# Sharing the fp16 high-part cast of the FFN loop between the vector and scalar engines

A Trainium2 kernel in raw Bass, reviewed for correctness before it was run.

## The reference

~~~python
import numpy as np
import jax
import jax.numpy as jnp
def _softmax(x, axis=-1):
    return jax.nn.softmax(x, axis=axis)
def _gelu(x):
    return jax.nn.gelu(x, approximate=True)
def _silu(x):
    return jax.nn.silu(x)
def _sigmoid(x):
    return jax.nn.sigmoid(x)
def _layernorm(x, axis=-1, eps=1e-05):
    m = jnp.mean(x, axis=axis, keepdims=True)
    v = jnp.var(x, axis=axis, keepdims=True)
    return (x - m) / jnp.sqrt(v + eps)
def _scatter_add(tgt, idx, src, axis=0):
    return tgt.at[idx].add(src)
def _segment_sum(src, seg, n):
    return jax.ops.segment_sum(src, seg, n)
kernel_name = 'mk_gnn_ffn_d1_gnn_r32_e7085c'
def setup_inputs(seed: int=0):
    np.random.seed(seed)
    _w = jnp.asarray
    def _rec_inputs():
        import jax
        import jax.numpy as jnp
        _gk = jax.random.key(seed)
        x = -0.0002117 + 1 * jax.random.normal(jax.random.fold_in(_gk, 1), (3125, 256), jnp.float32)
        src = jax.random.randint(jax.random.fold_in(_gk, 2), (50000,), 0, 3125, jnp.int32)
        dst = jnp.minimum((3125 * jax.random.uniform(jax.random.fold_in(_gk, 3), (50000,)) ** 2.0).astype(jnp.int32), 99999)
        _o = jnp.argsort(dst, stable=True)
        src = src[_o]
        dst = dst[_o]
        edge_weight = jax.random.uniform(jax.random.fold_in(_gk, 12), (50000,), jnp.float32, 0.0, 0.999999)
        return (x, src, dst, edge_weight)
    x, src, dst, edge_weight = _rec_inputs()
    def _L0_gnn_setup():
        import jax, jax.numpy as jnp
        import numpy as np
        N = 3125
        E = 50000
        IN_FEATS = 256
        OUT_FEATS = 256
        EPS_WSUM = 1e-08
        EPS_NORM = 1e-12
        key = jax.random.key(seed)
        k1, k2, k3, k4, k5 = jax.random.split(key, 5)
        x = jax.random.normal(k1, (N, IN_FEATS), dtype=jnp.float32)
        edge_index = jax.random.randint(k2, (2, E), 0, N, dtype=jnp.int64)
        edge_weight = jax.random.uniform(k3, (E,), dtype=jnp.float32)
        lim = float(np.sqrt(6.0 / (IN_FEATS + OUT_FEATS)) * np.sqrt(2.0))
        W_self = jax.random.uniform(k4, (OUT_FEATS, IN_FEATS), dtype=jnp.float32, minval=-lim, maxval=lim)
        W_neigh = jax.random.uniform(k5, (OUT_FEATS, IN_FEATS), dtype=jnp.float32, minval=-lim, maxval=lim)
        bias = jnp.zeros((OUT_FEATS,), dtype=jnp.float32)
        return {'x': x, 'edge_index': edge_index, 'edge_weight': edge_weight, 'W_self': W_self, 'W_neigh': W_neigh, 'bias': bias}
    _L0_gnn_all = _L0_gnn_setup()
    _L0_gnn_in = {k: v for k, v in _L0_gnn_all.items() if k in ('W_self', 'W_neigh', 'bias')}
    del _L0_gnn_all
    def _L0_ffn_setup():
        import jax, jax.numpy as jnp
        import numpy as np
        C = 256
        EPS = 1e-05
        N_ITERS = 30
        def _layernorm(x, w, bias):
            mu = jnp.mean(x, axis=-1, keepdims=True)
            var = jnp.mean(jnp.square(x - mu), axis=-1, keepdims=True)
            return (x - mu) * jax.lax.rsqrt(var + EPS) * w + bias
        key = jax.random.key(seed)
        kx, kw, kb, klw, klb = jax.random.split(key, 5)
        x = jax.random.normal(kx, (8, 64, C), dtype=jnp.float32)
        bound = 1.0 / np.sqrt(C)
        W = jax.random.uniform(kw, (C, C), minval=-bound, maxval=bound, dtype=jnp.float32)
        b = jax.random.uniform(kb, (C,), minval=-bound, maxval=bound, dtype=jnp.float32)
        ln_w = jnp.ones((C,), dtype=jnp.float32)
        ln_b = jnp.zeros((C,), dtype=jnp.float32)
        return {'x': x, 'ln_w': ln_w, 'ln_b': ln_b, 'W': W, 'b': b}
    _L0_ffn_all = _L0_ffn_setup()
    _L0_ffn_in = {k: v for k, v in _L0_ffn_all.items() if k in ('ln_w', 'ln_b', 'W', 'b')}
    del _L0_ffn_all
    return {'x': x, 'src': src, 'dst': dst, 'edge_weight': edge_weight, 'L0_gnn_W_self': _L0_gnn_in['W_self'], 'L0_gnn_W_neigh': _L0_gnn_in['W_neigh'], 'L0_gnn_bias': _L0_gnn_in['bias'], 'L0_ffn_ln_w': _L0_ffn_in['ln_w'], 'L0_ffn_ln_b': _L0_ffn_in['ln_b'], 'L0_ffn_W': _L0_ffn_in['W'], 'L0_ffn_b': _L0_ffn_in['b']}
def reference(x, src, dst, edge_weight, L0_gnn_W_self, L0_gnn_W_neigh, L0_gnn_bias, L0_ffn_ln_w, L0_ffn_ln_b, L0_ffn_W, L0_ffn_b):
    import jax
    import jax.numpy as jnp
    def _L0_gnn_ref(x, edge_index, edge_weight, W_self, W_neigh, bias):
        import jax, jax.numpy as jnp
        import numpy as np
        N = 3125
        E = 50000
        IN_FEATS = 256
        OUT_FEATS = 256
        EPS_WSUM = 1e-08
        EPS_NORM = 1e-12
        row, col = (edge_index[0], edge_index[1])
        weighted = x[row] * edge_weight[:, None]
        num = jax.ops.segment_sum(weighted, col, num_segments=N)
        wsum = jax.ops.segment_sum(edge_weight, col, num_segments=N)
        wsum = jnp.maximum(wsum, EPS_WSUM)
        neigh = num / wsum[:, None]
        out = x @ W_self.T + neigh @ W_neigh.T + bias
        nrm = jnp.maximum(jnp.linalg.norm(out, axis=-1, keepdims=True), EPS_NORM)
        return out / nrm
    def _L0_ffn_ref(x, ln_w, ln_b, W, b):
        import jax, jax.numpy as jnp
        import numpy as np
        C = 256
        EPS = 1e-05
        N_ITERS = 30
        def _layernorm(x, w, bias):
            mu = jnp.mean(x, axis=-1, keepdims=True)
            var = jnp.mean(jnp.square(x - mu), axis=-1, keepdims=True)
            return (x - mu) * jax.lax.rsqrt(var + EPS) * w + bias
        def step(h, _):
            h = h + 0.01 * jnp.tanh(h)
            h = h * jax.nn.sigmoid(h)
            h = _layernorm(h, ln_w, ln_b)
            h = jnp.einsum('bsc,dc->bsd', h, W) + b
            return (h, None)
        x, _ = jax.lax.scan(step, x, None, length=N_ITERS)
        return x
    edge_index = jnp.stack([src, dst])
    x = x + _L0_gnn_ref(_layernorm(x, axis=-1), edge_index, edge_weight, L0_gnn_W_self, L0_gnn_W_neigh, L0_gnn_bias)
    x = x + _L0_ffn_ref(_layernorm(x, axis=-1)[None], L0_ffn_ln_w, L0_ffn_ln_b, L0_ffn_W, L0_ffn_b)[0]
    return x
_drawn_inputs = setup_inputs
def setup_inputs(seed=0):
    import zlib
    import numpy as np
    out = dict(_drawn_inputs(seed))
    spreads = {'L0_gnn_bias': (0.0, 0.732), 'L0_ffn_ln_w': (1.0, 0.2), 'L0_ffn_ln_b': (0.0, 0.1)}
    factors = {}
    for name, (base, spread) in spreads.items():
        noise = np.random.default_rng([zlib.crc32(name.encode()), seed]).standard_normal(out[name].shape)
        drawn = base * np.exp(spread * noise) if base else spread * noise
        out[name] = jnp.asarray(drawn.astype(out[name].dtype))
    for name, factor in factors.items():
        out[name] = (out[name] * factor).astype(out[name].dtype)
    return out
~~~

## The kernel before

This version passed the check below.

~~~python
from contextlib import ExitStack
import concourse.bass as bass
from concourse import mybir
F32 = mybir.dt.float32
F16 = mybir.dt.float16
I32 = mybir.dt.int32
ALU = mybir.AluOpType
ACT = mybir.ActivationFunctionType
AX_X = mybir.AxisListType.X
def gnn_ffn_kernel(nc, x, src, dst, edge_weight, w_self, w_neigh, gnn_bias, ln_w, ln_b, w_ffn, b_ffn, out):
    N, C = x.shape
    E = src.shape[0]
    STEPS = 30
    LN_EPS = 1e-5
    EPS_WSUM = 1e-8
    EPS_NORM = 1e-12
    Y_SCALE = 100.0
    P = 125
    NT = N // P
    PT = 128
    KC = C // 128
    GT = 5
    NG = NT // GT
    W = 64
    W_SHIFT = 6
    EG = 256
    RQ = 98
    GROUPS = 2 * RQ
    LAST = E - (GROUPS - 1) * EG
    SPAN = N + W
    RING = 28
    RG = RING // 2
    SEG = 4
    SEGS = RING // SEG
    BODIES = GROUPS // RG
    assert N == NT * P and NT == NG * GT and C == 256 and 0 < LAST <= EG and E >= EG
    assert NT * KC * P <= RING * C and GROUPS % RG == 0 and RING % SEG == 0 and 1 << W_SHIFT == W
    ln1_dram = nc.dram_tensor("ln1_scratch", [N, C], F32, kind="Internal").ap()
    with ExitStack() as ctx:
        def sb(name, shape, dt=F32):
            return ctx.enter_context(nc.sbuf_tensor(name, shape, dt))
        def sem(name):
            return ctx.enter_context(nc.semaphore(name))
        x_sb = sb("x_sb", [P, NT, C])
        y_sb = sb("y_sb", [P, NT, C])
        work = sb("work", [P, NT, C])
        gath = sb("gath", [128, RING, C])
        hT = gath[:, :, :].rearrange("p r c -> p (r c)").bitcast(F16)[:, 0:NT * KC * 2 * PT].rearrange(
            "p (t k s n) -> p t k s n", t=NT, k=KC, s=2)[:, :, :, :, 0:P]
        lnT = sb("lnT", [128, 2, KC, P])
        numT = sb("numT", [128, KC + 1, SPAN])
        h16 = numT[0:P, :, :].rearrange("p a c -> p (a c)").bitcast(F16)[:, 0:NT * 2 * C].rearrange(
            "p (s t c) -> p s t c", t=NT, s=2)
        iota_f = sb("iota_f", [128, SPAN])
        small_i = sb("small_i", [128, 2, EG], I32)
        rows_w = sb("rows_w", [128, 2, EG])
        rows_d = sb("rows_d", [128, 2, EG])
        rows_s = sb("rows_s", [128, 2, EG])
        src_i = sb("src_i", [128, 2, EG], I32)
        tab_cols = sb("tab_cols", [128, 4])
        tab_max = sb("tab_max", [128, 2])
        tab_int = sb("tab_int", [128, 2], I32)
        tab = sb("tab", [1, GROUPS, 2], I32)
        dstT = sb("dstT", [128, GROUPS + 1, 2])
        wT = sb("wT", [128, GROUPS + 1, 2])
        srcT = sb("srcT", [128, GROUPS * 2 + RING], I32)
        idx = sb("idx", [128, RING], I32)
        onehot = sb("onehot", [128, 2, 2, W])
        ident = sb("ident", [128, 128])
        ident16 = sb("ident16", [128, 128], F16)
        ones = sb("ones", [128, 128])
        w_raw = sb("w_raw", [128, 3, KC, C])
        w_fold = sb("w_fold", [128, KC, C])
        wT_all = sb("wT_all", [128, 4, KC, C])
        w16 = sb("w16", [128, 2, KC, C], F16)
        rowmean = sb("rowmean", [128, KC])
        lnw_bc = sb("lnw_bc", [128, C])
        bias_bc = sb("bias_bc", [P, C])
        bff_bc = sb("bff_bc", [P, C])
        lnb_col = sb("lnb_col", [128, KC])
        lnb_mat = sb("lnb_mat", [128, KC, P])
        st = sb("st", [P, NT, 6])
        mv = sb("mv", [P, NT, 2])
        rstd = sb("rstd", [P, NT])
        ssq = sb("ssq", [P, NT])
        sd = sb("sd", [P, NT])
        mhalf = sb("mhalf", [P, GT])
        var_step = sb("var_step", [P, NG, 4, GT])
        ZB = 5
        psA = ctx.enter_context(nc.psum_tensor("psA", [128, 3, 512], F32))
        psB = ctx.enter_context(nc.psum_tensor("psB", [128, ZB, 512], F32))
        s_dst = sem("dst_loaded")
        s_src = sem("src_loaded")
        s_wts = sem("edge_weights_loaded")
        s_x = [sem(f"x_loaded_{g}") for g in range(NG)]
        s_par = sem("parameters_loaded")
        s_ident = sem("ident_made")
        s_cst = sem("constants_made")
        s_dve = sem("vector_chain")
        s_act = sem("scalar_chain")
        s_tabT = sem("table_transposed")
        s_tabE = sem("table_evicted")
        s_stat0 = sem("x_stats_ready")
        s_ln1 = sem("ln1_made")
        s_ln1w = sem("ln1_in_dram")
        s_wTt = sem("weights_transposed")
        s_wTe = sem("weights_evicted")
        s_fold = sem("weights_folded")
        s_bff = sem("ffn_bias_product")
        s_xT = sem("ln1_transposed")
        s_xTe = sem("ln1T_evicted")
        s_self = sem("self_product")
        s_selfe = sem("self_evicted")
        s_idx = sem("indices_ready")
        s_g = [sem(f"gathered_{r}") for r in range(RING)]
        s_oh = sem("onehot_ready")
        s_go = sem("gathers_go")
        s_win = sem("window_product")
        s_num = sem("window_added")
        s_pad = sem("padding_made")
        s_xoh = sem("extra_onehot_ready")
        s_xwin = sem("extra_window_product")
        s_xnum = sem("extra_window_added")
        s_neigh = sem("neigh_ready")
        s_np = sem("neigh_product")
        s_gsum = sem("gnn_row_summed")
        s_ss = sem("row_squares_summed")
        s_var = sem("x_variance_ready")
        s_sd = sem("deviation_ready")
        s_rec = sem("x_rstd_ready")
        s_y = sem("rows_ready")
        s_tanh = sem("tanh_ready")
        s_u = sem("u_ready")
        s_silu = sem("silu_ready")
        s_w16 = sem("split_weights_ready")
        s_hi = sem("high_part_ready")
        s_lo = sem("low_part_ready")
        s_bn = sem("stats_ready")
        s_rstd = sem("rstd_ready")
        s_dev = sem("variance_chain")
        s_vare = sem("variance_ready")
        s_pool = sem("pool_chain")
        s_hT = sem("h_transposed")
        s_hTe = sem("hT_evicted")
        s_z = sem("ffn_product")
        s_res = sem("result_ready")
        s_out = sem("out_written")
        block = ctx.enter_context(nc.Block())
        x_dram = x.rearrange("(t p) c -> p t c", p=P)
        ln1_out = ln1_dram.rearrange("(t p) c -> p t c", p=P)
        out_dram = out.rearrange("(t p) c -> p t c", p=P)
        psT = psA[:, :, :].rearrange("p b c -> p (b c)").bitcast(F16).rearrange("p (m n) -> p m n", n=PT)
        PAIRS = [(0, 2), (2, 4), (4, 5)]
        NP = len(PAIRS)
        HI_ON_ACT = ()
        U_ON_POOL = ()
        K_END = STEPS * NG
        LAG = 4
        def rows_of(g):
            return slice(g * GT, (g + 1) * GT)
        def z_bank(g, n):
            return (g * NP + n) % ZB
        def before(k, g, d, start, end):
            if end and g - d >= 0:
                return None
            if start and g - d < 0:
                return None
            return k - d, (g - d) % NG
        def ffn_slots(eng, slot):
            for g in range(NG):
                slot(g, g, True, False)
            with eng.Fori(1, STEPS) as it:
                for g in range(NG):
                    slot(it * NG + g, g, False, False)
            for g in range(LAG):
                slot(K_END + g, g, False, True)
        def load_edges(eng, table, tile, s):
            full = table[0:RQ * EG].rearrange("(r k) -> r k", k=EG)
            eng.dma_start(tile[0:RQ, 0, :], full).then_inc(s, 16)
            rest = table[RQ * EG:(GROUPS - 1) * EG].rearrange("(r k) -> r k", k=EG)
            eng.dma_start(tile[0:RQ - 1, 1, :], rest).then_inc(s, 16)
            tail = table[(GROUPS - 1) * EG:E].rearrange("(a k) -> a k", a=1)
            eng.dma_start(tile[RQ - 1:RQ, 1, 0:LAST], tail).then_inc(s, 16)
        def fill_edges(eng, table, tile, s):
            fill = table[E - (EG - LAST):E].rearrange("(a k) -> a k", a=1)
            eng.dma_start(tile[RQ - 1:RQ, 1, LAST:EG], fill).then_inc(s, 16)
        @block.sync
        def _(sp):
            load_edges(sp, dst, small_i, s_dst)
            fill_edges(sp, dst, small_i, s_dst)
            for g in range(NG):
                sp.dma_start(x_sb[:, g * GT:(g + 1) * GT, :], x_dram[:, g * GT:(g + 1) * GT, :]).then_inc(s_x[g], 16)
            for m, w in enumerate((w_self, w_neigh, w_ffn)):
                sp.dma_start(w_raw[:, m, :, :], w.rearrange("(k p) c -> p k c", p=128)).then_inc(s_par, 16)
            sp.dma_start(lnw_bc[:], ln_w.rearrange("(a c) -> a c", a=1).broadcast_to([128, C])).then_inc(s_par, 16)
            sp.dma_start(bias_bc[:], gnn_bias.rearrange("(a c) -> a c", a=1).broadcast_to([P, C])).then_inc(s_par, 16)
            sp.dma_start(bff_bc[:], b_ffn.rearrange("(a c) -> a c", a=1).broadcast_to([P, C])).then_inc(s_par, 16)
            sp.dma_start(lnb_col[:], ln_b.rearrange("(k p) -> p k", p=128), allow_slow_non_contiguous=True).then_inc(s_par, 16)
            for g in range(NG):
                sp.wait_ge(s_ln1, (g + 1) * GT)
                sp.dma_start(ln1_out[:, g * GT:(g + 1) * GT, :], work[:, g * GT:(g + 1) * GT, :]).then_inc(s_ln1w, 16)
            for g in range(NG):
                sp.wait_ge(s_res, g + 1)
                sp.dma_start(out_dram[:, g * GT:(g + 1) * GT, :], y_sb[:, g * GT:(g + 1) * GT, :]).then_inc(s_out, 16)
            sp.wait_ge(s_out, 16 * NG)
            sp.wait_ge(s_ln1w, 16 * NG)
        @block.gpsimd
        def _(pool):
            nc.gpsimd.memset(ident[:], 0.0).then_inc(s_pool, 1)
            pool.wait_ge(s_pool, 1)
            nc.gpsimd.affine_select(out=ident[:], in_=ident[:], compare_op=ALU.not_equal, fill=1.0, base=0,
                                    pattern=[[-1, 128]], channel_multiplier=1).then_inc(s_ident, 1)
            nc.gpsimd.memset(ones[:], 1.0).then_inc(s_cst, 1)
            nc.gpsimd.iota(iota_f[:], pattern=[[1, SPAN]], base=0, channel_multiplier=0,
                           allow_small_or_imprecise_dtypes=True).then_inc(s_cst, 1)
            nc.gpsimd.memset(mhalf[:], -0.5).then_inc(s_cst, 1)
            nc.gpsimd.memset(numT[:], 0.0).then_inc(s_num, 1)
            pool.wait_ge(s_ln1w, 16 * NG)
            with pool.Fori(0, BODIES) as i:
                for seg in range(SEGS):
                    pool.wait_ge(s_idx, i * SEGS + (seg + 1))
                    pool.sem_inc(s_go, 1)
                    for r in range(seg * SEG, (seg + 1) * SEG):
                        nc.gpsimd.indirect_dma_start(
                            out=gath[:, r, :], out_offset=None, in_=ln1_dram[:, :],
                            in_offset=bass.IndirectOffsetOnAxis(ap=idx[:, r:r + 1], axis=0)).then_inc(s_g[r], 16)
            def low_part(k, g):
                pool.wait_ge(s_hi, k + 1)
                nc.gpsimd.tensor_tensor(h16[:, 1, rows_of(g), :], work[:, rows_of(g), :], h16[:, 0, rows_of(g), :],
                                        ALU.subtract).then_inc(s_lo, 1)
            def sum_u(k, g):
                if g in U_ON_POOL:
                    pool.wait_ge(s_tanh, k + 1)
                    nc.gpsimd.tensor_tensor(work[:, rows_of(g), :], work[:, rows_of(g), :], y_sb[:, rows_of(g), :],
                                            ALU.add).then_inc(s_u, 1)
            def rstd_of(k, g):
                pool.wait_ge(s_vare, k + 1)
                nc.gpsimd.tensor_tensor(rstd[:, rows_of(g)], var_step[:, g, 3, :], mhalf[:, :], ALU.pow).then_inc(s_rstd, 1)
            def slot(k, g, start, end):
                if not end:
                    sum_u(k, g)
                if b := before(k, g, 1, start, end):
                    low_part(*b)
                if b := before(k, g, 2, start, end):
                    rstd_of(*b)
            pool.wait_ge(s_cst, 3)
            pool.wait_ge(s_y, NG * NP)
            ffn_slots(pool, slot)
        @block.scalar
        def _(act):
            load_edges(act, src, src_i, s_src)
            fill_edges(act, src, src_i, s_src)
            act.wait_ge(s_dve, 1)
            load_edges(act, edge_weight, rows_w, s_wts)
            for g in range(NG):
                act.wait_ge(s_var, g + 1)
                nc.scalar.activation(sd[:, g * GT:(g + 1) * GT], rstd[:, g * GT:(g + 1) * GT], ACT.Sqrt).then_inc(s_sd, 1)
            for m in range(4):
                act.wait_ge(s_wTt, m + 1)
                nc.scalar.copy(wT_all[:, m, :, :], psB[:, m % 2, 0:KC * C].rearrange("p (k c) -> p k c", k=KC)).then_inc(s_wTe, 1)
            for t in range(NT):
                act.wait_ge(s_xT, t + 1)
                if t >= 2:
                    act.wait_ge(s_self, t - 1)
                nc.scalar.copy(lnT[:, t % 2, :, :], psA[:, t % 2, 0:KC * P].rearrange("p (k n) -> p k n", k=KC)).then_inc(s_xTe, 1)
            for t in range(NT):
                act.wait_ge(s_gsum, t + 1)
                nc.scalar.activation(work[:, t, :], y_sb[:, t, :], ACT.Square, accum_out=ssq[:, t:t + 1]).then_inc(s_ss, 1)
            act.wait_ge(s_ss, NT)
            nc.scalar.activation(sd[:, :], ssq[:, :], ACT.Sqrt).then_inc(s_sd, 1)
            act.wait_ge(s_dve, 4)
            nc.scalar.activation(sd[:, :], rstd[:, :], ACT.Sqrt).then_inc(s_sd, 1)
            def evict(k, g):
                act.wait_ge(s_hT, k + 1)
                nc.scalar.copy(hT[:, rows_of(g), :, :, :].rearrange("p j k s n -> p (j k s) n"),
                               psT[:, 0:GT * KC * 2, 0:P]).then_inc(s_hTe, 1)
            def tanh_rows(k, g):
                act.wait_ge(s_y, k * NP + NP)
                nc.scalar.activation(work[:, rows_of(g), :], y_sb[:, rows_of(g), :], ACT.Tanh, scale=1.0 / Y_SCALE).then_inc(s_tanh, 1)
            def silu_rows(k, g):
                act.wait_ge(s_u, k + 1)
                nc.scalar.activation(work[:, rows_of(g), :], work[:, rows_of(g), :], ACT.Silu, scale=1.0 / Y_SCALE).then_inc(s_silu, 1)
            def high_part(k, g):
                if g in HI_ON_ACT:
                    act.wait_ge(s_silu, k + 1)
                    nc.scalar.copy(h16[:, 0, rows_of(g), :], work[:, rows_of(g), :]).then_inc(s_hi, 1)
            def slot(k, g, start, end):
                if not end:
                    tanh_rows(k, g)
                if b := before(k, g, 1, start, end):
                    silu_rows(*b)
                if b := before(k, g, 3, start, end):
                    evict(*b)
                if b := before(k, g, 1, start, end):
                    high_part(*b)
            act.wait_ge(s_sd, NG + 2)
            ffn_slots(act, slot)
        @block.vector
        def _(dve):
            nc.vector.memset(rows_w[:], 0.0).then_inc(s_dve, 1)
            nc.vector.memset(srcT[:], 0).then_inc(s_tabE, 1)
            nc.vector.memset(dstT[:, GROUPS, :], 0.0).then_inc(s_pad, 1)
            nc.vector.memset(wT[:, GROUPS, :], 0.0).then_inc(s_pad, 1)
            nc.vector.memset(tab_max[:], 0.0).then_inc(s_xnum, 1)
            dve.wait_ge(s_dst, 64)
            nc.vector.tensor_copy(rows_d[0:RQ, :, :], small_i[0:RQ, :, :]).then_inc(s_tabE, 1)
            dve.wait_ge(s_tabE, 2)
            nc.vector.tensor_reduce(tab_cols[0:RQ, 0:2], rows_d[0:RQ, :, :], AX_X, ALU.min).then_inc(s_tabE, 1)
            nc.vector.tensor_reduce(tab_max[0:RQ, :], rows_d[0:RQ, :, :], AX_X, ALU.max).then_inc(s_tabE, 1)
            dve.wait_ge(s_tabE, 4)
            nc.vector.tensor_tensor(tab_int[0:RQ, :], tab_max[0:RQ, :], tab_cols[0:RQ, 0:2], ALU.subtract).then_inc(s_tabE, 1)
            for q in range(2):
                nc.vector.tensor_scalar(rows_d[0:RQ, q, :], rows_d[0:RQ, q, :], tab_cols[0:RQ, q:q + 1], None,
                                        ALU.subtract).then_inc(s_tabE, 1)
            dve.wait_ge(s_tabE, 7)
            nc.vector.tensor_scalar(small_i[0:RQ, 0, 0:2], tab_int[0:RQ, :], W_SHIFT, None,
                                    ALU.arith_shift_right).then_inc(s_tabE, 1)
            dve.wait_ge(s_tabE, 8)
            nc.vector.tensor_scalar(tab_cols[0:RQ, 2:4], small_i[0:RQ, 0, 0:2], 1.0, None, ALU.add).then_inc(s_tabE, 1)
            dve.wait_ge(s_src, 64)
            nc.vector.tensor_copy(rows_s[0:RQ, :, :], src_i[0:RQ, :, :]).then_inc(s_tabE, 1)
            def x_stats(g):
                tiles = range(g * GT, (g + 1) * GT)
                dve.wait_ge(s_x[g], 16)
                for t in tiles:
                    nc.vector.bn_stats(st[:, t, :], x_sb[:, t, :]).then_inc(s_stat0, 1)
                dve.wait_ge(s_stat0, g * 2 * GT + GT)
                for t in tiles:
                    nc.vector.bn_aggr(mv[:, t, :], st[:, t, :]).then_inc(s_stat0, 1)
                dve.wait_ge(s_stat0, (g + 1) * 2 * GT)
                nc.vector.tensor_scalar(rstd[:, g * GT:(g + 1) * GT], mv[:, g * GT:(g + 1) * GT, 1], LN_EPS, None,
                                        ALU.add).then_inc(s_var, 1)
            def x_scale(g):
                dve.wait_ge(s_sd, g + 1)
                nc.vector.reciprocal(ssq[:, g * GT:(g + 1) * GT], sd[:, g * GT:(g + 1) * GT]).then_inc(s_rec, 1)
                dve.wait_ge(s_rec, g + 1)
                for t in range(g * GT, (g + 1) * GT):
                    nc.vector.tensor_scalar(work[:, t, :], x_sb[:, t, :], mv[:, t, 0:1], ssq[:, t:t + 1],
                                            ALU.subtract, ALU.mult).then_inc(s_ln1, 1)
            x_stats(0)
            per = GROUPS * 2
            dve.wait_ge(s_tabT, 1)
            nc.vector.tensor_copy(srcT[:, 0:per].rearrange("p (g h) -> p h g", h=2),
                                  psA[:, 0, 0:per].rearrange("p (h g) -> p h g", h=2)).then_inc(s_tabE, 1)
            dve.wait_ge(s_tabT, 2)
            nc.vector.tensor_copy(dstT[:, 0:GROUPS, :].rearrange("p g h -> p h g"),
                                  psA[:, 1, 0:per].rearrange("p (h g) -> p h g", h=2)).then_inc(s_tabE, 1)
            dve.wait_ge(s_tabT, 3)
            nc.vector.tensor_copy(tab[:, :, :].rearrange("p g a -> p a g"), psB[0:1, 0, 0:2 * GROUPS].rearrange("p (a g) -> p a g", a=2)).then_inc(s_tabE, 1)
            dve.wait_ge(s_tabT, 4)
            nc.vector.tensor_copy(wT[:, 0:GROUPS, :].rearrange("p g h -> p h g"),
                                  psB[:, 1, 0:per].rearrange("p (h g) -> p h g", h=2)).then_inc(s_tabE, 1)
            dve.wait_ge(s_tabE, 14)
            for seg in range(SEGS):
                a = seg * SEG
                nc.vector.tensor_copy(idx[:, a:a + SEG], srcT[:, a:a + SEG]).then_inc(s_idx, 1)
            for g in range(NG):
                if g + 1 < NG:
                    x_stats(g + 1)
                x_scale(g)
            dve.wait_ge(s_par, 7 * 16)
            for k in range(KC):
                nc.vector.tensor_tensor(w_fold[:, k, :], w_raw[:, 2, k, :], lnw_bc[:, :], ALU.mult).then_inc(s_fold, 1)
            dve.wait_ge(s_fold, KC)
            nc.vector.tensor_reduce(rowmean[:, :], w_fold[:, :, :], AX_X, ALU.add).then_inc(s_fold, 1)
            dve.wait_ge(s_fold, KC + 1)
            nc.vector.tensor_scalar(tab_max[:, :], rowmean[:, :], 1.0 / C, None, ALU.mult).then_inc(s_fold, 1)
            dve.wait_ge(s_fold, KC + 2)
            for k in range(KC):
                nc.vector.tensor_scalar(w_fold[:, k, :], w_fold[:, k, :], tab_max[:, k:k + 1], Y_SCALE * float(C) ** 0.5,
                                        ALU.subtract, ALU.mult).then_inc(s_fold, 1)
            for k in range(KC):
                nc.vector.tensor_copy(lnb_mat[:, k, :], lnb_col[:, k:k + 1].broadcast_to([128, P])).then_inc(s_fold, 1)
            dve.wait_ge(s_wTe, 4)
            nc.vector.tensor_copy(w16[:, 0, :, :], wT_all[:, 3, :, :]).then_inc(s_w16, 1)
            dve.wait_ge(s_w16, 1)
            nc.vector.tensor_tensor(w16[:, 1, :, :], wT_all[:, 3, :, :], w16[:, 0, :, :], ALU.subtract).then_inc(s_w16, 1)
            nc.vector.tensor_copy(ident16[:, :], ident[:, :]).then_inc(s_w16, 1)
            dve.wait_ge(s_bff, 1)
            nc.vector.tensor_tensor(bff_bc[:, :], bff_bc[:, :], psB[0:P, 0, 0:C], ALU.add).then_inc(s_fold, 1)
            dve.wait_ge(s_fold, KC + 2 + 2 * KC + 1)
            nc.vector.tensor_scalar(bff_bc[:, :], bff_bc[:, :], Y_SCALE, None, ALU.mult).then_inc(s_fold, 1)
            for t in range(NT):
                dve.wait_ge(s_self, t + 1)
                nc.vector.tensor_tensor(y_sb[:, t, :], psB[0:P, (t + 1) % 2, 0:C], bias_bc[:, :], ALU.add).then_inc(s_selfe, 1)
            extra = dve.alloc_register("vector_extra_windows")
            column = dve.alloc_register("window_column")
            entry = [dve.alloc_register(f"vector_entry_{n}") for n in range(2 * RG)]
            dve.reg_mov(extra, 0)
            def make_onehot(o, g, k, s):
                for h in range(2):
                    nc.vector.tensor_scalar(o[:, h, :], iota_f[:, 0:W] if k is None else iota_f[:, bass.ds(k * W, W)],
                                            dstT[:, bass.ds(g, 1), h], wT[:, bass.ds(g, 1), h],
                                            ALU.is_equal, ALU.mult).then_inc(s, 1)
            def add_window(at, slot, s):
                cols = numT[:, :, bass.ds(at, W)]
                nc.vector.tensor_tensor(cols, cols, psB[:, slot, 0:(KC + 1) * W].rearrange("p (c w) -> p c w", w=W),
                                        ALU.add).then_inc(s, 1)
            dve.wait_ge(s_pad, 2)
            dve.wait_ge(s_cst, 3)
            make_onehot(onehot[:, 0, :, :], 0, None, s_oh)
            with dve.Fori(0, BODIES) as i:
                dve.load(entry, tab[0:1, bass.ds(i * RG, RG), :].rearrange("a g b -> a (g b)"))
                for j in range(RG):
                    g = i * RG + j
                    make_onehot(onehot[:, (j + 1) % 2, :, :], g + 1, None, s_oh)
                    dve.wait_ge(s_win, g + 1)
                    dve.wait_ge(s_num, g + 1)
                    dve.wait_ge(s_xnum, dve.snap(extra, min_val=0, max_val=GROUPS * SPAN // W) + 1)
                    add_window(dve.snap(entry[2 * j], min_val=0, max_val=N - 1), j % 2, s_num)
                    count = dve.snap(entry[2 * j + 1], min_val=1, max_val=SPAN // W)
                    with dve.If(count > 1):
                        dve.reg_add(column, entry[2 * j], W)
                        with dve.Fori(1, count) as k:
                            done = dve.snap(extra, min_val=0, max_val=GROUPS * SPAN // W)
                            make_onehot(onehot[:, j % 2, :, :], g, k, s_xoh)
                            dve.wait_ge(s_num, g + 2)
                            dve.wait_ge(s_xnum, done + 1)
                            dve.wait_ge(s_xwin, done + 1)
                            add_window(dve.snap(column, min_val=0, max_val=N - 1), j % 2, s_xnum)
                            dve.reg_add(column, column, W)
                            dve.reg_add(extra, extra, 1)
                    if j % 2:
                        a = (j // 2) * SEG
                        nc.vector.tensor_copy(idx[:, a:a + SEG],
                                              srcT[:, bass.ds((i + 1) * RING + a, SEG)]).then_inc(s_idx, 1)
            dve.wait_ge(s_idx, SEGS * (BODIES + 1))
            nc.vector.tensor_scalar(numT[:, KC, 0:N], numT[:, KC, 0:N], EPS_WSUM, None, ALU.max).then_inc(s_neigh, 1)
            dve.wait_ge(s_neigh, 1)
            nc.vector.reciprocal(numT[:, KC, 0:N], numT[:, KC, 0:N]).then_inc(s_neigh, 1)
            dve.wait_ge(s_neigh, 2)
            for k in range(KC):
                nc.vector.tensor_tensor(numT[:, k, 0:N], numT[:, k, 0:N], numT[:, KC, 0:N], ALU.mult).then_inc(s_neigh, 1)
            for t in range(NT):
                dve.wait_ge(s_np, t + 1)
                nc.vector.tensor_tensor(y_sb[:, t, :], psB[0:P, t % 2, 0:C], y_sb[:, t, :], ALU.add).then_inc(s_gsum, 1)
            dve.wait_ge(s_sd, NG + 1)
            nc.vector.tensor_scalar(rstd[:, :], sd[:, :], EPS_NORM, None, ALU.max).then_inc(s_dve, 1)
            dve.wait_ge(s_dve, 2)
            nc.vector.reciprocal(ssq[:, :], rstd[:, :]).then_inc(s_dve, 1)
            dve.wait_ge(s_dve, 3)
            for t in range(NT):
                nc.vector.scalar_tensor_tensor(out=x_sb[:, t, :], in0=y_sb[:, t, :], scalar=ssq[:, t:t + 1],
                                               in1=x_sb[:, t, :], op0=ALU.mult, op1=ALU.add).then_inc(s_neigh, 1)
            for t in range(NT):
                dve.wait_ge(s_neigh, 2 + KC + t + 1)
                nc.vector.bn_stats(st[:, t, :], x_sb[:, t, :]).then_inc(s_neigh, 1)
            dve.wait_ge(s_neigh, 2 + KC + 2 * NT)
            for t in range(NT):
                nc.vector.bn_aggr(mv[:, t, :], st[:, t, :]).then_inc(s_neigh, 1)
            dve.wait_ge(s_neigh, 2 + KC + 3 * NT)
            nc.vector.tensor_scalar(rstd[:, :], mv[:, :, 1], LN_EPS, None, ALU.add).then_inc(s_dve, 1)
            dve.wait_ge(s_sd, NG + 2)
            nc.vector.reciprocal(ssq[:, :], sd[:, :]).then_inc(s_dve, 1)
            dve.wait_ge(s_dve, 5)
            nc.vector.tensor_scalar(ssq[:, :], ssq[:, :], Y_SCALE, None, ALU.mult).then_inc(s_dve, 1)
            dve.wait_ge(s_dve, 6)
            for t in range(NT):
                ins = nc.vector.tensor_scalar(y_sb[:, t, :], x_sb[:, t, :], mv[:, t, 0:1], ssq[:, t:t + 1],
                                              ALU.subtract, ALU.mult)
                if t % GT + 1 in [b for _, b in PAIRS]:
                    ins.then_inc(s_y, 1)
            def sum_u(k, g):
                if g not in U_ON_POOL:
                    dve.wait_ge(s_tanh, k + 1)
                    nc.vector.tensor_tensor(work[:, rows_of(g), :], work[:, rows_of(g), :], y_sb[:, rows_of(g), :],
                                            ALU.add).then_inc(s_u, 1)
            def high_part(k, g):
                if g in HI_ON_ACT:
                    return
                dve.wait_ge(s_silu, k + 1)
                nc.vector.tensor_copy(h16[:, 0, rows_of(g), :], work[:, rows_of(g), :]).then_inc(s_hi, 1)
            def stats(k, g):
                dve.wait_ge(s_silu, k + 1)
                for t in range(g * GT, (g + 1) * GT):
                    nc.vector.bn_stats(st[:, t, :], work[:, t, :]).then_inc(s_bn, 1)
            def differences(k, g):
                sg = st[:, rows_of(g), :]
                dve.wait_ge(s_bn, k * GT + GT)
                nc.vector.tensor_tensor(var_step[:, g, 0, :], sg[:, :, 1], sg[:, :, 4], ALU.subtract).then_inc(s_dev, 1)
                nc.vector.scalar_tensor_tensor(out=var_step[:, g, 1, :], in0=sg[:, :, 2], scalar=C * LN_EPS, in1=sg[:, :, 5],
                                               op0=ALU.add, op1=ALU.add).then_inc(s_dev, 1)
            def square(k, g):
                dve.wait_ge(s_dev, k * 3 + 1)
                nc.vector.scalar_tensor_tensor(out=var_step[:, g, 2, :], in0=var_step[:, g, 0, :], scalar=C / 4.0, in1=var_step[:, g, 0, :],
                                               op0=ALU.mult, op1=ALU.mult).then_inc(s_dev, 1)
            def variance(k, g):
                dve.wait_ge(s_dev, k * 3 + 3)
                nc.vector.tensor_tensor(var_step[:, g, 3, :], var_step[:, g, 2, :], var_step[:, g, 1, :], ALU.add).then_inc(s_vare, 1)
            def next_rows(k, g, n):
                a, b = PAIRS[n]
                dve.wait_ge(s_z, k * NP + (n + 1))
                for j in range(a, b):
                    ins = nc.vector.scalar_tensor_tensor(
                        out=y_sb[:, g * GT + j, :], in0=psB[0:P, z_bank(g, n), (j - a) * C:(j - a + 1) * C],
                        scalar=rstd[:, g * GT + j:g * GT + j + 1], in1=bff_bc[:, :], op0=ALU.mult, op1=ALU.add)
                ins.then_inc(s_y, 1)
            def slot(k, g, start, end):
                b2, b3 = before(k, g, 2, start, end), before(k, g, LAG, start, end)
                if b2:
                    differences(*b2)
                if b3:
                    dve.wait_ge(s_rstd, b3[0] + 1)
                    next_rows(*b3, 0)
                if b2:
                    square(*b2)
                if b3:
                    next_rows(*b3, 1)
                if b2:
                    variance(*b2)
                if b3:
                    next_rows(*b3, 2)
                if not end:
                    sum_u(k, g)
                if b := before(k, g, 1, start, end):
                    high_part(*b)
                if b := before(k, g, 1, start, end):
                    stats(*b)
            ffn_slots(dve, slot)
            for g in range(NG):
                dve.wait_ge(s_y, (K_END + g + 1) * NP)
                nc.vector.scalar_tensor_tensor(out=y_sb[:, rows_of(g), :], in0=y_sb[:, rows_of(g), :], scalar=1.0 / Y_SCALE,
                                               in1=x_sb[:, rows_of(g), :], op0=ALU.mult, op1=ALU.add).then_inc(s_res, 1)
        @block.tensor
        def _(pe):
            def transpose(o, i, n):
                return nc.tensor.transpose(o, i, ident[0:n, 0:n])
            pe.wait_ge(s_ident, 1)
            pe.wait_ge(s_tabE, 10)
            for table, o, s in ((rows_s, psA[:, 0, :], None), (rows_d, psA[:, 1, :], None)):
                for h in range(2):
                    for q in range(2):
                        at = h * GROUPS + q * RQ
                        mm = transpose(o[:, at:at + RQ], table[0:RQ, q, h * 128:(h + 1) * 128], RQ)
                mm.then_inc(s_tabT, 1)
            for c in range(4):
                mm = transpose(psB[0:1, 0, c * RQ:(c + 1) * RQ], tab_cols[0:RQ, c:c + 1], RQ)
            mm.then_inc(s_tabT, 1)
            pe.wait_ge(s_wts, 48)
            for h in range(2):
                for q in range(2):
                    at = h * GROUPS + q * RQ
                    mm = transpose(psB[:, 1, at:at + RQ], rows_w[0:RQ, q, h * 128:(h + 1) * 128], RQ)
            mm.then_inc(s_tabT, 1)
            pe.wait_ge(s_par, 7 * 16)
            pe.wait_ge(s_tabE, 14)
            for m in range(4):
                if m >= 2:
                    pe.wait_ge(s_wTe, m - 1)
                if m == 3:
                    pe.wait_ge(s_fold, KC + 2 + 2 * KC)
                for ki in range(KC):
                    for ko in range(KC):
                        w = w_raw[:, m, ko, ki * 128:(ki + 1) * 128] if m < 3 else w_fold[:, ko, ki * 128:(ki + 1) * 128]
                        mm = transpose(psB[:, m % 2, ki * C + ko * 128:ki * C + (ko + 1) * 128], w, 128)
                mm.then_inc(s_wTt, 1)
            pe.wait_ge(s_wTe, 4)
            for k in range(KC):
                mm = nc.tensor.matmul(psB[0:P, 0, 0:C], lnb_mat[:, k, :], wT_all[:, 2, k, :], start=(k == 0), stop=(k == KC - 1))
            mm.then_inc(s_bff, 1)
            pe.wait_ge(s_ln1, NT)
            for t in range(NT + 1):
                if t < NT:
                    if t >= 2:
                        pe.wait_ge(s_xTe, t - 1)
                    for k in range(KC):
                        mm = transpose(psA[:, t % 2, k * P:(k + 1) * P], work[:, t, k * 128:(k + 1) * 128], P)
                    mm.then_inc(s_xT, 1)
                if t >= 1:
                    n = t - 1
                    pe.wait_ge(s_xTe, n + 1)
                    if n == 1:
                        pe.wait_ge(s_fold, KC + 2 + 2 * KC + 1)
                    if n >= 2:
                        pe.wait_ge(s_selfe, n - 1)
                    for k in range(KC):
                        mm = nc.tensor.matmul(psB[0:P, (n + 1) % 2, 0:C], lnT[:, n % 2, k, :], wT_all[:, 0, k, :],
                                              start=(k == 0), stop=(k == KC - 1))
                    mm.then_inc(s_self, 1)
            pe.wait_ge(s_selfe, NT)
            pe.wait_ge(s_cst, 3)
            extra = pe.alloc_register("tensor_extra_windows")
            entry = [pe.alloc_register(f"tensor_entry_{n}") for n in range(2 * RG)]
            pe.reg_mov(extra, 0)
            def window(j, s):
                for c in range(KC + 1):
                    for h in range(2):
                        rows = gath[:, 2 * j + h, c * 128:(c + 1) * 128] if c < KC else ones[:, :]
                        mm = nc.tensor.matmul(psB[:, j % 2, c * W:(c + 1) * W], rows, onehot[:, j % 2, h, :],
                                              start=(h == 0), stop=(h == 1))
                mm.then_inc(s, 1)
            pe.wait_ge(s_num, 1)
            with pe.Fori(0, BODIES) as i:
                pe.load(entry, tab[0:1, bass.ds(i * RG, RG), :].rearrange("a g b -> a (g b)"))
                for j in range(RG):
                    g = i * RG + j
                    for h in range(2):
                        pe.wait_ge(s_g[2 * j + h], i * 16 + 16)
                    pe.wait_ge(s_oh, g * 2 + 2)
                    window(j, s_win)
                    count = pe.snap(entry[2 * j + 1], min_val=1, max_val=SPAN // W)
                    with pe.If(count > 1):
                        with pe.Fori(1, count) as k:
                            pe.wait_ge(s_xoh, pe.snap(extra, min_val=0, max_val=GROUPS * SPAN // W) * 2 + 2)
                            window(j, s_xwin)
                            pe.reg_add(extra, extra, 1)
            pe.wait_ge(s_neigh, 2 + KC)
            for t in range(NT):
                if t >= 2:
                    pe.wait_ge(s_gsum, t - 1)
                for k in range(KC):
                    mm = nc.tensor.matmul(psB[0:P, t % 2, 0:C], numT[:, k, t * P:(t + 1) * P], wT_all[:, 1, k, :],
                                          start=(k == 0), stop=(k == KC - 1))
                mm.then_inc(s_np, 1)
            pe.wait_ge(s_gsum, NT)
            def transposes(k, g):
                pe.wait_ge(s_lo, k + 1)
                for j in range(GT):
                    for c in range(KC):
                        for part in range(2):
                            mm = nc.tensor.transpose(psT[:, (j * KC + c) * 2 + part, 0:P],
                                                     h16[:, part, g * GT + j, c * 128:(c + 1) * 128],
                                                     ident16[0:P, 0:P])
                mm.then_inc(s_hT, 1)
            def products(k, g):
                pe.wait_ge(s_hTe, k + 1)
                for n, (a, b) in enumerate(PAIRS):
                    pe.wait_ge(s_y, k * NP + (n + 1 + NG * NP - ZB))
                    for j in range(a, b):
                        terms = [(c, hp, wp) for c in range(KC) for hp, wp in ((0, 0), (0, 1), (1, 0))]
                        for c, hp, wp in terms:
                            mm = nc.tensor.matmul(psB[0:P, z_bank(g, n), (j - a) * C:(j - a + 1) * C],
                                                  hT[:, g * GT + j, c, hp, :], w16[:, wp, c, :],
                                                  start=((c, hp, wp) == terms[0]), stop=((c, hp, wp) == terms[-1]))
                    mm.then_inc(s_z, 1)
            def slot(k, g, start, end):
                if b := before(k, g, 2, start, end):
                    if c := before(k, g, 3, start, end):
                        pe.wait_ge(s_hTe, c[0] + 1)
                    transposes(*b)
                if b := before(k, g, 3, start, end):
                    products(*b)
            pe.wait_ge(s_w16, 3)
            ffn_slots(pe, slot)
_INS = ['x', 'src', 'dst', 'edge_weight', 'L0_gnn_W_self', 'L0_gnn_W_neigh', 'L0_gnn_bias', 'L0_ffn_ln_w',
        'L0_ffn_ln_b', 'L0_ffn_W', 'L0_ffn_b']
def kernel(**inputs):
    import numpy as _np
    import concourse.bacc as _bacc
    from concourse import mybir as _mybir
    from concourse.bass_utils import run_bass_kernel_spmd as _run
    nc = _bacc.Bacc("TRN2", target_bir_lowering=False, num_devices=1)
    arrays, args = {}, []
    for name in _INS:
        a = _np.ascontiguousarray(inputs[name])
        arrays[f"in_{name}_dram"] = a
        args.append(nc.dram_tensor(f"in_{name}_dram", a.shape, _mybir.dt.from_np(a.dtype), kind="ExternalInput").ap())
    out = nc.dram_tensor("out_0_dram", inputs['x'].shape, _mybir.dt.float32, kind="ExternalOutput").ap()
    gnn_ffn_kernel(nc, *args, out)
    r = _run(nc, [arrays], core_ids=[0])
    return r.results[0]["out_0_dram"]
~~~

## The change

In each FFN step the SiLU result is split into an fp16 high part and an fp16 low part so that the products can run on fp16 operands. This version gives the high-part cast of row groups 1 and 3 to the scalar engine through `HI_ON_ACT`, and leaves groups 0, 2 and 4 on the vector engine. The aim is to take load off the vector engine, which also does the sums, the statistics and the PSUM epilogue. Both engines report on the same counter `s_hi`, which Pool reads in item order.

~~~diff
--- before.py
+++ after.py
@@ -151,9 +151,9 @@
         out_dram = out.rearrange("(t p) c -> p t c", p=P)
         psT = psA[:, :, :].rearrange("p b c -> p (b c)").bitcast(F16).rearrange("p (m n) -> p m n", n=PT)
         PAIRS = [(0, 2), (2, 4), (4, 5)]
         NP = len(PAIRS)
-        HI_ON_ACT = ()
+        HI_ON_ACT = (1, 3)
         U_ON_POOL = ()
         K_END = STEPS * NG
         LAG = 4
         def rows_of(g):
~~~

## The check

The check is the build for the chip, then a run in the instruction-level simulator with its race detector on. The run must end, and the outputs must be finite and agree with the reference within bounds. The ways it can end:

A. it passes
B. a data race: two accesses to the same memory (SBUF, PSUM or DRAM) that nothing orders, a PSUM bank conflict among them
C. a semaphore race: a wait that different increments can meet, or an increment or clear that is not ordered with a wait and can change what the wait sees
D. deadlock or hang: instructions wait on each other for ever, whether the build finds the cycle, the simulator stops, or the run times out
E. NaN or inf turns up in an output or on the way
F. wrong values: finite, but they differ from the reference by more than the check allows
G. a read of memory that was never written or still holds another tile's data, or an access out of bounds
H. the build refuses the kernel: no space, an operand or instruction that the hardware rules do not allow, or a check of the builder such as low-precision accumulation
I. the chip stops the program with an error

## The review, before the run

The only effect of the change is on `high_part`. Items are k = 5·it + g. Items with g in {1, 3} are now cast by `nc.scalar.copy(...).then_inc(s_hi, 1)`, the rest by `nc.vector.tensor_copy(...).then_inc(s_hi, 1)`.

**Counts.** Over 30 steps ACT adds 60 and DVE adds 90. The total is 150, as Pool needs. In the prologue ACT casts item 1 in its slot 2 and item 3 in its slot 4. The epilogue's only high part is item 149 (g=4), on DVE. None is lost or doubled.

**`s_hi`: two producers, one partial wait (least trust).** Pool's `low_part` uses `pool.wait_ge(s_hi, k + 1)`. This means "items 0..k are cast" only if the increments land in item order. While DVE was the sole producer, program order gave that.

- ACT item, then DVE item: DVE's cast of item 2 waits `s_silu >= 3`. ACT's SiLU of item 2 is in ACT slot 3, after the cast of item 1 in slot 2. This direction is ordered.
- DVE item, then ACT item: DVE slot 1 runs `sum_u(1)`, then `high_part(0)`, then `stats(0)`. ACT slot 2 runs tanh(2), SiLU(1) and the cast of item 1. Tanh(2) needs `s_y >= 9`, already met by the initial 15. SiLU(1) needs `s_u >= 2`, posted by `sum_u(1)` before DVE casts item 0. The cast waits only on ACT's own `s_silu >= 2`. No wait puts ACT's increment after DVE's.

So Pool's wait `s_hi >= 1` for item 0 can be met by ACT's increment for item 1.

The steady state is the same. For item 6 (ACT slot 7):
- tanh(7) needs `s_y >= 24`, from `next_rows` of item 2 in DVE slot 6.
- SiLU(6) needs `sum_u(6)`, also in DVE slot 6.
- `evict(4)` reaches back through `s_hT` and `s_lo` only to the cast of item 4.

DVE's cast of item 5 follows `sum_u(6)` in slot 6 and is covered by none of these. Pool's `s_hi >= 6` can be met by either engine, in both ACT-owned groups of every step. Where it matters, Pool would read `h16[:, 0, rows_of(0), :]` before DVE wrote it.

**Timing.** After `sum_u`, DVE casts 1280 elements per partition. In the same time ACT must run a 1280-element SiLU and then a cast of that size. DVE very probably finishes first, so values would come out right in a run. That is luck of duration, not an order. The rest of the kernel avoids this: `s_x` and `s_g` are per-slot semaphores, counters shared by several DMAs are waited at their full total, and the mixed `s_num` has DVE wait for Pool's increment before adding its own.

**`h16` reuse.** ACT's overwrite for item 6 follows `evict(4)`, which waits `s_hT >= 5`, so PE has finished the transposes of item 1. Safe.

**`h16` over `numT`.** ACT passed all `s_gsum` waits, so the neighbour products that read `numT` are done. Safe.

**`work`.** ACT reads it after `s_silu`. The next overwrite is tanh of k+5, gated by `s_y` from `next_rows` of item k, which lies downstream of that item's low part. Safe apart from the `s_hi` ambiguity.

**Deadlock.** ACT's cast of s−1 follows `evict(s−3)`, whose chain needs the cast of s−3 from an earlier slot. No cycle.

**PSUM and build.** The copy is SBUF to SBUF, `[125, 5, 256]` fp32 to fp16. No bank or PSUM write rule is involved, and the operand shapes are plain.

**Numerics.** The low part is computed from the stored high part, so a rounding difference between engines would be compensated. Safe.

A detector that follows ordering rather than observed times should object to the counter itself. If it credits only the increments seen, the run passes. If it blames the read of `h16`, it appears as a data race.

A 0.21, B 0.10, C 0.64, D 0.01, E 0.01, F 0.01, G 0.01, H 0.01, I 0.00

Forecast: C

## The result

The version failed with a semaphore race.

~~~text
SemaphoreRace: Activation (I-451) increments semaphore 175:high_part_ready from 1 to 2 and is not ordered after Pool (I-226)'s wait for it >= 1, which can be met by DVE (I-2088) (incremented it to 1) and also by this update: on hardware the wait may pass after either.
~~~

## The repair

A later version passed the same check. Against the failing version:

~~~diff
--- before.py
+++ after.py
@@ -130,10 +130,10 @@
         s_rec = sem("x_rstd_ready")
         s_y = sem("rows_ready")
         s_tanh = sem("tanh_ready")
-        s_u = sem("u_ready")
+        s_u = [sem(f"u_ready_{g}") for g in range(NG)]
         s_silu = sem("silu_ready")
         s_w16 = sem("split_weights_ready")
-        s_hi = sem("high_part_ready")
+        s_hi = [sem(f"high_part_ready_{g}") for g in range(NG)]
         s_lo = sem("low_part_ready")
         s_bn = sem("stats_ready")
         s_rstd = sem("rstd_ready")
@@ -152,8 +152,8 @@
         psT = psA[:, :, :].rearrange("p b c -> p (b c)").bitcast(F16).rearrange("p (m n) -> p m n", n=PT)
         PAIRS = [(0, 2), (2, 4), (4, 5)]
         NP = len(PAIRS)
-        HI_ON_ACT = (1, 3)
-        U_ON_POOL = ()
+        HI_ON_ACT = (0, 2)
+        U_ON_POOL = (1, 3)
         K_END = STEPS * NG
         LAG = 4
         def rows_of(g):
@@ -225,14 +225,14 @@
                             out=gath[:, r, :], out_offset=None, in_=ln1_dram[:, :],
                             in_offset=bass.IndirectOffsetOnAxis(ap=idx[:, r:r + 1], axis=0)).then_inc(s_g[r], 16)
             def low_part(k, g):
-                pool.wait_ge(s_hi, k + 1)
+                pool.wait_ge(s_hi[g], k + (NG - g))
                 nc.gpsimd.tensor_tensor(h16[:, 1, rows_of(g), :], work[:, rows_of(g), :], h16[:, 0, rows_of(g), :],
                                         ALU.subtract).then_inc(s_lo, 1)
             def sum_u(k, g):
                 if g in U_ON_POOL:
                     pool.wait_ge(s_tanh, k + 1)
                     nc.gpsimd.tensor_tensor(work[:, rows_of(g), :], work[:, rows_of(g), :], y_sb[:, rows_of(g), :],
-                                            ALU.add).then_inc(s_u, 1)
+                                            ALU.add).then_inc(s_u[g], NG)
             def rstd_of(k, g):
                 pool.wait_ge(s_vare, k + 1)
                 nc.gpsimd.tensor_tensor(rstd[:, rows_of(g)], var_step[:, g, 3, :], mhalf[:, :], ALU.pow).then_inc(s_rstd, 1)
@@ -278,12 +278,12 @@
                 act.wait_ge(s_y, k * NP + NP)
                 nc.scalar.activation(work[:, rows_of(g), :], y_sb[:, rows_of(g), :], ACT.Tanh, scale=1.0 / Y_SCALE).then_inc(s_tanh, 1)
             def silu_rows(k, g):
-                act.wait_ge(s_u, k + 1)
+                act.wait_ge(s_u[g], k + (NG - g))
                 nc.scalar.activation(work[:, rows_of(g), :], work[:, rows_of(g), :], ACT.Silu, scale=1.0 / Y_SCALE).then_inc(s_silu, 1)
             def high_part(k, g):
                 if g in HI_ON_ACT:
                     act.wait_ge(s_silu, k + 1)
-                    nc.scalar.copy(h16[:, 0, rows_of(g), :], work[:, rows_of(g), :]).then_inc(s_hi, 1)
+                    nc.scalar.copy(h16[:, 0, rows_of(g), :], work[:, rows_of(g), :]).then_inc(s_hi[g], NG)
             def slot(k, g, start, end):
                 if not end:
                     tanh_rows(k, g)
@@ -464,12 +464,12 @@
                 if g not in U_ON_POOL:
                     dve.wait_ge(s_tanh, k + 1)
                     nc.vector.tensor_tensor(work[:, rows_of(g), :], work[:, rows_of(g), :], y_sb[:, rows_of(g), :],
-                                            ALU.add).then_inc(s_u, 1)
+                                            ALU.add).then_inc(s_u[g], NG)
             def high_part(k, g):
                 if g in HI_ON_ACT:
                     return
                 dve.wait_ge(s_silu, k + 1)
-                nc.vector.tensor_copy(h16[:, 0, rows_of(g), :], work[:, rows_of(g), :]).then_inc(s_hi, 1)
+                nc.vector.tensor_copy(h16[:, 0, rows_of(g), :], work[:, rows_of(g), :]).then_inc(s_hi[g], NG)
             def stats(k, g):
                 dve.wait_ge(s_silu, k + 1)
                 for t in range(g * GT, (g + 1) * GT):
~~~

## Which parts matter

Each of these was run through the same check:

- only the part of the repair at lines 155 to 156 (from `HI_ON_ACT = (1, 3)`) of the failing version: failed with a semaphore race ("SemaphoreRace: Activation (I-453) waits for semaphore $172 u_ready >= 1, which can be met by DVE (I-2092) (incremented it to 1) and also by Pool (I-226) (incremented it to 2): on hardware the wait may pass after either.")
- the repair without its part at lines 155 to 156 (from `HI_ON_ACT = (1, 3)`) of the failing version: passed the check

## Why

**Cause.** `HI_ON_ACT = (1, 3)` moves the casts of groups 1 and 3 to the scalar engine. Both `high_part` functions still end in `.then_inc(s_hi, 1)`. Pool's `low_part` still has `pool.wait_ge(s_hi, k + 1)`, which is meant to say "items 0 to k are cast". A sum of increments from two engines says that only if the increments cannot change places.

**The message.**
- A wait for 1 exists only at k = 0, so Pool (I-226) is waiting for the cast of item 0.
- DVE owns group 0, so the increment to 1 by DVE (I-2088) is that cast.
- The scalar engine's first increment is item 1. With DVE already at 1, it is the one that goes from 1 to 2, so it is I-451.

**Why nothing orders them.** In its slot 1, DVE runs `sum_u(1)`, then `high_part(0)`. In its slot 2, the scalar engine runs tanh of item 2, SiLU of item 1, `evict` (nothing yet), then the cast of item 1.
- That tanh needs `s_y` of 9, and 15 is there from the start.
- That SiLU needs `s_u` of 2, which `sum_u(1)` posts before DVE casts item 0.
- The cast waits only for `s_silu` of 2, the scalar engine's own counter.

No wait holds the scalar increment behind DVE's cast or behind Pool's wait, so either engine can bring the counter to 1. In the run DVE came first. The checker objected to the missing order, not to a value.

The other direction is ordered: DVE's cast of item 2 waits for `s_silu` of 3, which follows the scalar cast of item 1 in program order.

**What removes it.** These repair lines do it together:
- `s_hi = [sem(f"high_part_ready_{g}") for g in range(NG)]`
- `.then_inc(s_hi[g], NG)` in both `high_part` functions
- `pool.wait_ge(s_hi[g], k + (NG - g))`

Each group belongs to one engine for the whole loop, so each counter has one producer. For k = 5·it + g the wait is 5·it + 5, reached exactly by the (it + 1)th increment of 5. The step of `NG` keeps the threshold linear in k, with no division of the loop register. This is a cure: the wait can now be met only by the cast whose rows Pool reads.

**What the part runs decide.** The repair without its change to `HI_ON_ACT` and `U_ON_POOL` passed. So the split (1, 3) is fine once the counters are separate, and the new choice of groups is not needed for the cure.

The new groups alone failed. `U_ON_POOL = (1, 3)` gave `s_u` two producers, and Activation's wait for `u_ready >= 1` could be met by DVE or by Pool. It is the same fault on a second counter.

**What has nothing to do with it.** With `U_ON_POOL = ()`, `s_u` has DVE as its only producer, as in the version that passed. The `s_u` split is then not needed for this fault. It is needed for the work that the repair moves to Pool. Splitting `s_hi` alone was not run.

**Not settled.** The report names one pair. By the code the same pattern returns at each item of groups 1 and 3 in every step, but no run lists those. The run of the new groups alone stopped at `u_ready`, so it shows nothing about `s_hi` under (0, 2).

## On a chip

It could do harm: if the scalar cast of item k+1 finishes before DVE's cast of item k, Pool can subtract a high part not yet written, which leaves the low part silently wrong. The Trainium skill, "Trainium Architecture — The Big Picture", says that engines run in parallel and synchronise only through semaphores, and the code has no wait that excludes this order. No run shows that the scalar engine ever gets ahead.

## The review in hindsight

The forecast and the cause were right. The deciding step took each direction of the hand-over separately and listed every wait ahead of the scalar cast: "No wait puts ACT's increment after DVE's." From that came the very pair in the tool's message: "Pool's wait `s_hi >= 1` for item 0 can be met by ACT's increment for item 1."

Weighing C above B was also sound: the review held that the detector should object to the counter itself, and it did.

One step is less complete than it sounds: "DVE very probably finishes first". It compares only the work left to each engine. The Trainium skill, "SBUF — State Buffer", says that a DVE cast in a 2-port mode blocks fully behind a GpSimd instruction that started first. By its layout DVE's cast can enter such a mode. For items after the first, Pool's earlier `low_part` may therefore hold it up while the scalar engine goes on with tanh and SiLU, but not with its cast, which comes after an `evict` that needs the same `low_part` finished. This did not affect the forecast, and no run measured these times.

## What to carry to other kernels

When work counted by one semaphore is divided between engines and a wait takes less than the full total, check for each neighbouring pair of items, in both directions, that some wait orders the earlier increment before the later one; program order gave this only while one engine did it all. Where it is missing, one cure is a counter for each slot (here each row group) that one engine alone raises, with the threshold counted in that counter's own increments. The Trainium skill, "DMA: Bandwidth & Descriptors", gives the same advice for transfers in flight: one semaphore per slot, not one per stream. Every counter whose work is divided and that is waited on at less than its full total needs this check, as the second failure on `u_ready` shows.
